# A change to a kernel

A Trainium2 kernel in Tile. Each change is traced through the code before it is run; then its result is given, and at the end why.

## The kernel

This version passes the check below. Parts that the changes do not touch are left out, as marked.

~~~python
from collections import deque
from contextlib import ExitStack
import numpy as np
import concourse.bass as bass
from concourse import mybir
from concourse._compat import with_exitstack
from concourse.masks import make_identity
F32 = mybir.dt.float32
F32R = mybir.dt.float32r
BF16 = mybir.dt.bfloat16
U32 = mybir.dt.uint32
AF = mybir.ActivationFunctionType
ALU = mybir.AluOpType
AX = mybir.AxisListType
PSUM = bass.MemoryType.PSUM
DRAM = bass.MemoryType.DRAM
P = 128
EPS = 1e-5
# ... lines 19 to 25 left out
def attn_moe_kernel(
    ctx: ExitStack,
    tc,
    x: bass.AP,
    wq: bass.AP,
    wk: bass.AP,
    wv: bass.AP,
    wp: bass.AP,
    wo: bass.AP,
    bv: bass.AP,
    bo: bass.AP,
    cols: bass.AP,
    hmask: bass.AP,
    sinu: bass.AP,
    gate_w: bass.AP,
    w1: bass.AP,
    w2: bass.AP,
    out: bass.AP,
):
    nc = tc.nc
    B, S, D = x.shape
    E, _, FF = w1.shape
    H, HD = 16, 16
    NB = S // P
    DC = D // P
    FC = FF // P
    CAP = 2 * S // E
    RW = D + E
    VW = HD + 1
    assert (S, D, E, CAP, FC) == (512, 256, 8, P, 8) and B % 16 == 0
    const = ctx.enter_context(tc.tile_pool(name="const", bufs=1))
    dram = ctx.enter_context(tc.tile_pool(name="dram", bufs=1, space=DRAM))
    ident = const.tile([P, P], F32, name="ident")
    make_identity(nc, ident)
    cl = const.tile([P, 5, 2], F32, name="cl")
    nc.sync.dma_start(cl, cols)
    bvb = const.tile([P, D], F32, name="bvb")
    nc.sync.dma_start(bvb, bv.partition_broadcast(P))
    bob = const.tile([P, 1, D], F32, name="bob")
    nc.sync.dma_start(bob[:, 0, :], bo.partition_broadcast(P))
    qb = const.tile([P, DC], F32, name="qb")
    nc.vector.tensor_tensor(qb, cl[:, BQ, :], cl[:, U, :], ALU.add)
    nc.vector.tensor_scalar(qb, qb, 0.25, None, ALU.mult)
    idx = [const.tile([P, P], U32, name=f"idx_{k}") for k in range(B // 16)]
    rows = [dram.tile([S, RW], F32, name=f"rows_{b}", tag=f"rows_{b}") for b in range(B)]
    moe = [dram.tile([S, D], F32, name=f"moe_{b}", tag=f"moe_{b}") for b in range(B)]
    park = [dram.tile([S, D], F32, name=f"park_{b}", tag=f"park_{b}") for b in range(B)]
    wts = {
        n: [const.tile([P, DC, D], F32R, name=f"{n}_{h}") for h in ("hi", "lo")]
        for n in ("wq", "wk", "wv", "wo")
    }
    pst = const.tile([SLOTS * HD + 3, H, S], BF16, name="pst")
    qst = [const.tile([SLOTS * HD + 3, 4, S], BF16, name=f"qst_{i}") for i in range(3)]
    kst = [const.tile([SLOTS * HD, 4, S], BF16, name=f"kst_{i}") for i in range(3)]
    for t in qst:
        nc.vector.memset(t[SLOTS * HD :], 1.0)
    vts = [const.tile([P, NB, H * VW + 15], F32, name=f"vt_{i}") for i in range(2)]
    for t in vts:
        nc.gpsimd.memset(t, 1.0)
    with ExitStack() as ph:
        sp = ph.enter_context(tc.tile_pool(name="set", bufs=2))
        s1 = ph.enter_context(tc.tile_pool(name="set1", bufs=1))
        ps = ph.enter_context(tc.tile_pool(name="ps_set", bufs=2, space=PSUM))
        def headwise(t):
            return t.rearrange("p k (h c x) -> p k c h x", h=8, c=2)
        for name, src in (("wq", wq), ("wk", wk), ("wv", wv), ("wo", wo)):
            raw = sp.tile([P, DC, D], F32, tag="wraw", name=f"{name}_raw")
            nc.sync.dma_start(raw, src.rearrange("(c p) d -> p c d", p=P))
            if name in ("wq", "wk"):
                srt = sp.tile([P, DC, 2, 8, HD], F32, tag="wsrt", name=f"{name}_srt")
                for k in range(DC):
                    nc.vector.tensor_scalar(
                        srt[:, k], headwise(raw)[:, k], 0.25 if name == "wq" else 1.0, None,
                        ALU.mult,
                    )
                raw = srt.rearrange("p k c h x -> p k (c h x)")
            hi, lo = wts[name]
            nc.vector.tensor_copy(hi, raw)
            nc.vector.tensor_tensor(lo, raw, hi.bitcast(F32), ALU.subtract)
        raw = sp.tile([P, DC, D], F32, tag="wraw", name="wp_raw")
        nc.sync.dma_start(raw, wp.rearrange("(c p) d -> p c d", p=P))
        wps = sp.tile([P, DC, 2, 8, HD], F32, tag="wsrt", name="wp_srt")
        for k in range(DC):
            nc.vector.tensor_copy(wps[:, k], headwise(raw)[:, k])
        sn = s1.tile([P, DC, S], F32, name="sn")
        nc.sync.dma_start(sn, sinu.rearrange("(c p) s -> p c s", p=P))
        hm = s1.tile([P, DC, H], F32, name="hm")
        nc.sync.dma_start(hm, hmask)
        vmu = s1.tile([P, DC], F32, name="vmu")
        nc.vector.tensor_tensor(vmu, cl[:, V, :], cl[:, U, :], ALU.subtract)
        def thirds(src, n, name):
            parts = []
            for i in range(3):
                t = s1.tile([n, S], BF16, name=f"{name}_{i}")
                nc.vector.tensor_copy(t, src)
                if i < 2:
                    nc.vector.tensor_tensor(src, src, t, ALU.subtract)
                parts.append(t)
            return parts
        posT = []
        for c in range(DC):
            pp = ps.tile([P, S], F32, tag="pp", name=f"pp_{c}")
            for dc in range(DC):
                nc.tensor.matmul(
                    pp, wps[:, dc, c].rearrange("p h x -> p (h x)"), sn[:, dc, :],
                    start=(dc == 0), stop=(dc == DC - 1),
                )
            t = s1.tile([P, S], F32, name=f"posT_{c}")
            nc.vector.tensor_scalar(t, pp, cl[:, BP, c : c + 1], None, ALU.add)
            posT.append(t)
            nc.vector.tensor_scalar(hm[:, c, :], hm[:, c, :], vmu[:, c : c + 1], None, ALU.mult)
        pc = ps.tile([P, S], F32, tag="pp", name="pcr")
        for c in range(DC):
            nc.tensor.matmul(pc[:H], hm[:, c, :], posT[c], start=(c == 0), stop=(c == DC - 1))
        cr = s1.tile([H, S], F32, name="cr")
        nc.vector.tensor_copy(cr, pc[:H])
        crd = dram.tile([3, H, S], BF16, name="crd")
        for i, t in enumerate(thirds(cr, H, "crp")):
            nc.sync.dma_start(crd[i], t)
        nc.sync.dma_start(pst[SLOTS * HD :], crd)
        pv = pst.rearrange("p (h c) s -> p c h s", c=2)
        for c in range(DC):
            pd = dram.tile([3, P, S], BF16, name=f"posd_{c}")
            for i, t in enumerate(thirds(posT[c], P, f"posp_{c}")):
                nc.sync.dma_start(pd[i], t)
            for sl in range(SLOTS):
# ... lines 152 to 290 stand in the diff
        lo = m2.tile([P, 2, 256], F32R, tag="lo", name=f"{name}_lo")
        nc.vector.tensor_tensor(lo, src, hi.bitcast(F32), ALU.subtract)
        return hi, lo
    def product(dst, pairs, first=True, last=True):
        n = len(pairs)
        for i, ((lh, ll), (rh, rl)) in enumerate(pairs):
            nc.tensor.matmul(dst, lh, rh, start=first and i == 0, stop=False)
            nc.tensor.matmul(dst, lh, rl, start=False, stop=False)
            nc.tensor.matmul(dst, ll, rh, start=False, stop=last and i == n - 1)
    PASS = 330
    parts = {}
    def project(b):
        qp = m1.tile([P, 3, 2, S], BF16, tag="qp", name=f"qp_{b}")
        kp = m1.tile([P, 3, 2, S], BF16, tag="kp", name=f"kp_{b}")
        vt = vts[b % 2]
        parts[b] = (qp, kp)
        src = rows[b].rearrange("(t p) d -> p t d", p=P)
        for h in range(2):
            xr = m3.tile([P, 2, RW], F32, tag="xr", name=f"pxr_{b}_{h}")
            nc.gpsimd.dma_start(xr, src[:, 2 * h : 2 * h + 2])
            yield 0
            px = ps_h.tile([P, 2, 256], F32, tag="h", name=f"pxT_{b}_{h}")
            for dc in range(DC):
                for t in range(2):
                    nc.tensor.transpose(
                        px[:, dc, t * P : (t + 1) * P], xr[:, t, dc * P : (dc + 1) * P], ident
                    )
            xh, xl = halves(px, f"px_{b}_{h}")
            yield 440
            cs = slice(h * 256, h * 256 + 256)
            for name, dst, bias in (("wq", qp, qb), ("wk", kp, cl[:, BK, :])):
                wh, wl = wts[name]
                pq = ps_h.tile([P, 2, 256], F32, tag="h", name=f"p{name}_{b}_{h}")
                for c in range(2):
                    fs = slice(c * P, (c + 1) * P)
                    product(
                        pq[:, c, :],
                        [((wh[:, dc, fs], wl[:, dc, fs]), (xh[:, dc, :], xl[:, dc, :]))
                         for dc in range(DC)],
                    )
                r = m1.tile([P, 2, 256], F32, tag="res", name=f"r{name}_{b}_{h}")
                for c in range(2):
                    nc.scalar.activation(
                        dst[:, 0, c, cs], pq[:, c, :], AF.Identity, bias=bias[:, c : c + 1]
                    )
                    nc.vector.scalar_tensor_tensor(
                        r[:, c, :], pq[:, c, :], bias[:, c : c + 1], dst[:, 0, c, cs],
                        ALU.add, ALU.subtract,
                    )
                nc.scalar.copy(dst[:, 1, :, cs], r)
                nc.vector.tensor_tensor(dst[:, 2, :, cs], r, dst[:, 1, :, cs], ALU.subtract)
                yield 4 * PASS
            wh, wl = wts["wv"]
            pv = ps_h.tile([P, 2, 256], F32, tag="h", name=f"pv_{b}_{h}")
            for t in range(2):
                ts = slice(t * P, (t + 1) * P)
                product(
                    pv[:, t, :],
                    [((xh[:, dc, ts], xl[:, dc, ts]), (wh[:, dc, :], wl[:, dc, :]))
                     for dc in range(DC)],
                )
            for t in range(2):
                nc.vector.tensor_tensor(
                    vt[:, 2 * h + t, : H * VW].rearrange("p (h d) -> p h d", d=VW)[:, :, :HD],
                    pv[:, t, :].rearrange("p (h d) -> p h d", d=HD),
                    bvb.rearrange("p (h d) -> p h d", d=HD), ALU.add,
                )
            yield 4 * PASS
    def stack(u):
        b, w = divmod(u, 4)
        for dst, src, slots in ((qst[u % 3], parts[b][0], Q_SLOTS), (kst[u % 3], parts[b][1], K_SLOTS)):
            dv = dst.rearrange("p (i c) s -> p i c s", c=2)
            for i in range(2):
                r0 = (2 * w + i) * HD
                for sl in range(SLOTS):
                    nc.sync.dma_start(
                        dv[sl * HD : (sl + 1) * HD, i], src[r0 : r0 + HD, slots[sl]]
                    )
    attn = {}
    parked, summed = set(), set()
    def merge(u, pav):
        b, w = divmod(u, 4)
        if w == 0:
            attn[b] = m1.tile([P, NB, D], F32, tag="attn", name=f"attn_{b}")
        pt = ps_h.tile([P, NB, 4, 32], F32, tag="h", name=f"pavT_{u}")
        for t in range(NB):
            nc.tensor.transpose(
                pt[:, t].rearrange("p j d -> p (j d)"), pav[:, t * P : (t + 1) * P], ident
            )
        rs = m2.tile([P, NB, 4, 1], F32, tag="rs", name=f"rs_{u}")
        nc.vector.reciprocal(rs, pt[:, :, :, HD : HD + 1])
        nc.vector.tensor_tensor(
            attn[b][:, :, 64 * w : 64 * w + 64].rearrange("p t (j d) -> p t j d", d=HD),
            pt[:, :, :, :HD], rs.to_broadcast([P, NB, 4, HD]), ALU.mult,
        )
        yield 440
        if w == 3:
            yield from finish(b)
    def finish(b):
        at = attn.pop(b)
        wh, wl = wts["wo"]
        for h in range(2):
            sl = slice(2 * h * P, (2 * h + 2) * P)
            xb = m2.tile([P, 2, D], F32, tag="xb", name=f"xb_{b}_{h}")
            nc.gpsimd.dma_start(xb, x[b, sl].rearrange("(t p) d -> p t d", p=P))
            nc.gpsimd.tensor_tensor(xb, xb, bob.to_broadcast([P, 2, D]), ALU.add)
            pa = ps_h.tile([P, 2, 256], F32, tag="h", name=f"paT_{b}_{h}")
            for c in range(2):
                for t in range(2):
                    nc.tensor.transpose(
                        pa[:, c, t * P : (t + 1) * P], at[:, 2 * h + t, c * P : (c + 1) * P], ident
                    )
            ah, al = halves(pa, f"pa_{b}_{h}")
            yield 440
            po = ps_h.tile([P, 2, 256], F32, tag="h", name=f"po_{b}_{h}")
            for t in range(2):
                ts = slice(t * P, (t + 1) * P)
                product(
                    po[:, t, :],
                    [((ah[:, c, ts], al[:, c, ts]), (wh[:, c, :], wl[:, c, :])) for c in range(2)],
                )
            nc.vector.tensor_tensor(xb, po, xb, ALU.add)
            nc.gpsimd.dma_start(park[b][sl].rearrange("(t p) d -> p t d", p=P), xb)
            yield 4 * PASS
        parked.add(b)
# ... lines 416 to 438 stand in the diff
            )
            nc.gpsimd.dma_start(raw[:, 1, :], w2[e, f * P : (f + 1) * P, :])
            hi = pwt.tile([P, 2, 256], F32R, tag="whi", name=f"whi_{e}_{f}")
            lo = pwt.tile([P, 2, 256], F32R, tag="wlo", name=f"wlo_{e}_{f}")
            nc.scalar.copy(hi, raw)
            nc.vector.tensor_tensor(lo, raw, hi.bitcast(F32), ALU.subtract)
            wtile[e, f] = (hi, lo)
        def gather(e, p):
            xr = m3.tile([P, 2, RW], F32, tag="xr", name=f"xg_{e}_{p}")
            for i in range(2):
                b = 2 * p + i
                r = b % 16 * E + e
                nc.gpsimd.indirect_dma_start(
                    out=xr[:, i, :], out_offset=None, in_=rows[b][:, :],
                    in_offset=bass.IndirectOffsetOnAxis(ap=idx[b // 16][:, r : r + 1], axis=0),
                )
            return xr
        def transposed(e, p, xr):
            px = ps_h.tile([P, 2, 256], F32, tag="h", name=f"xT_{e}_{p}")
            for dc in range(DC):
                for i in range(2):
                    nc.tensor.transpose(
                        px[:, dc, i * P : (i + 1) * P], xr[:, i, dc * P : (dc + 1) * P], ident
                    )
            return halves(px, f"x_{e}_{p}")
        def hidden(e, p, fp, xh, xl):
            ph = ps_h.tile([P, 2, 256], F32, tag="h", name=f"h_{e}_{p}_{fp}")
            for k in range(2):
                wh, wl = wtile[e, 2 * fp + k]
                product(
                    ph[:, k, :],
# ... lines 470 to 483 stand in the diff
            gh, gl = g
            for k in range(2):
                wh, wl = wtile[e, 2 * fp + k]
                for i in range(2):
                    ts = slice(i * P, (i + 1) * P)
                    product(
                        acc[:, i, :], [((gh[:, k, ts], gl[:, k, ts]), (wh[:, 1, :], wl[:, 1, :]))],
                        first=(fp == 0 and k == 0 and i == 0), last=(fp == FC // 2 - 1 and k == 1 and i == 1),
# ... lines 492 to 537 stand in the diff
        credit += ns
        while first_queue and (drain or credit > 0):
            c = next(first_queue[0], None)
            if c is None:
                first_queue.popleft()
            else:
                credit -= c
        while credit > 0 and not drain:
            c = next(second, None)
            if c is None:
                credit = 0.0
                break
# ... lines 550 to 556 stand in the diff
    def positions(s):
        n, j = divmod(s, 4)
        u, rb = divmod(n, NB)
# ... lines 560 to 566 stand in the diff
        nc.tensor.matmul(
            pp, qst[u % 3][:, j, rb * P : (rb + 1) * P], pst[:, head_of(u, j), :],
            start=True, stop=True,
        )
        nc.scalar.copy(stg[:, j % 2, 1:], pp)
        if j % 2 == 1:
            nc.scalar.dma_start(
                raws[u][j - 1 : j + 1, rb * P : (rb + 1) * P, :].rearrange("j p s -> p j s"), stg
            )
    def fetch(pair):
        n, p = divmod(pair, 2)
        u, rb = divmod(n, NB)
        shifted = raws[u].rearrange("j r s -> j (r s)")[:, S:].rearrange("j (r s) -> r j s", s=S)
        sc = psc.tile([P, 2, S], F32, tag="sc", name=f"sc_{n}_{p}")
        nc.sync.dma_start(sc, shifted[rb * P : (rb + 1) * P, 2 * p : 2 * p + 2])
        scs[pair] = sc
    def scores(s):
        n, j = divmod(s, 4)
        u, rb = divmod(n, NB)
        sc = scs[s // 2][:, j % 2, :]
        pc = ps_s.tile([P, S], F32, tag="s", name=f"pc_{n}_{j}")
        nc.tensor.matmul(
            pc, qst[u % 3][: SLOTS * HD, j, rb * P : (rb + 1) * P], kst[u % 3][:, j, :],
            start=True, stop=True,
        )
        mx = m3.tile([P, 1], F32, tag="mx", name=f"mx_{n}_{j}")
        nc.vector.tensor_tensor_reduce(sc, pc, sc, 1.0, -3.0e38, ALU.add, ALU.max, mx)
        nc.vector.tensor_scalar(sc, sc, mx, None, ALU.subtract)
    def exponents(s):
        n, j = divmod(s, 4)
        half = n % 2
        sc = scs[s // 2][:, j % 2, :]
        if half == 0:
            ets[j] = pet.tile([P, NB, 256], F32, tag="et", name=f"et_{n}_{j}")
        pt = ps_t.tile([P, NB, P], F32, tag="t", name=f"pt_{n}_{j}")
        for t in range(NB):
            nc.tensor.transpose(pt[:, t, :], sc[:, t * P : (t + 1) * P], ident)
        nc.scalar.activation(ets[j][:, :, half * P : half * P + P], pt, AF.Exp)
        if j % 2 == 1:
            del scs[s // 2]
        return ets[j]
    def weigh(n, et):
        u, rb = divmod(n, NB)
        vt = vts[u // 4 % 2]
        pav = ps_h.tile([P, 256], F32, tag="h", name=f"pav_{n}")
        for t in range(NB):
            for j in range(4):
                h0 = head_of(u, j) * VW
                nc.tensor.matmul(
                    pav[32 * j : 32 * j + 32, :], vt[:, t, h0 : h0 + 32], et[j][:, t, :],
                    start=(t == 0), stop=(t == NB - 1),
                )
        if rb == 1:
            pavs[0] = m1.tile([P, S], F32, tag="pav", name=f"pavs_{n}")
# ... lines 621 to 626 stand in the diff
    LEAD = 16
    pending = None
    for s in range(-LEAD, 4 * NS + 1):
        if s % LEAD == 0:
            fill(0, drain=True)
            u = s // LEAD
            if u + 2 < NU:
                stack(u + 2)
            if (u + 3) % 4 == 0 and u + 3 < NU:
                first_queue.append(project((u + 3) // 4))
        if 0 <= s + 2 < 4 * NS:
            scores(s + 2)
        if 0 <= s < 4 * NS:
            exponents(s)
        if s + LEAD < 4 * NS:
            positions(s + LEAD)
        if s % 2 == 1 and 0 <= (s - 1) // 2 + 4 < 2 * NS:
            fetch((s - 1) // 2 + 4)
        if pending:
            weigh(*pending)
            pending = None
        if s >= 0 and s % 8 == 7:
            pending = (s // 4, dict(ets))
        fill(FILL)
    fill(0, drain=True)
    for _ in second:
        pass
    fill(0, drain=True)
def _sinusoids(seq: int, dim: int) -> np.ndarray:
    pos = np.arange(seq, dtype=np.float32)
    idx = np.arange(dim // 2, dtype=np.float32)
    inv_freq = np.float32(1.0) / np.float32(10000.0) ** (np.float32(2.0) * idx / np.float32(dim))
    ang = pos[:, None] * inv_freq[None, :]
    return np.ascontiguousarray(np.concatenate([np.sin(ang), np.cos(ang)], axis=-1).T)
def kernel(**inputs):
    import concourse.bacc as bacc
    import concourse.tile as tile
    from concourse.bass_utils import run_bass_kernel_spmd as run
    given = {k.split("_", 1)[1]: np.ascontiguousarray(v) for k, v in inputs.items()}
    a = {k.removeprefix("attn_").removeprefix("ffn_"): v for k, v in given.items()}
    columns = [
        a[k].reshape(8, 2, 16).transpose(0, 2, 1).reshape(P, 2) for k in ("bq", "bk", "u", "v", "bp")
    ]
    head = 2 * (np.arange(P)[:, None] // 16) + np.arange(2)[None, :]
    hmask = np.where(head[:, :, None] == np.arange(16), np.float32(0.25), np.float32(0.0))
    arrays = {k: a[k] for k in ("x", "Wq", "Wk", "Wv", "Wp", "Wo", "bv", "bo")}
    arrays["cols"] = np.ascontiguousarray(np.stack(columns, axis=1))
    arrays["hmask"] = np.ascontiguousarray(hmask.astype(np.float32))
    arrays["sinu"] = _sinusoids(a["x"].shape[1], a["x"].shape[2])
    arrays |= {k: a[k] for k in ("gate_w", "w1", "w2")}
    arrays = {f"in_{k}": v for k, v in arrays.items()}
    nc = bacc.Bacc("TRN2", target_bir_lowering=False, num_devices=1)
    args = [
        nc.dram_tensor(k, v.shape, mybir.dt.from_np(v.dtype), kind="ExternalInput").ap()
        for k, v in arrays.items()
    ]
    out = nc.dram_tensor("out_0", a["x"].shape, F32, kind="ExternalOutput").ap()
    with tile.TileContext(nc) as tc:
        attn_moe_kernel(tc, *args, out)
    r = run(nc, [arrays], core_ids=[0])
    return r.results[0]["out_0"]
~~~

## The check

Each version is built for the chip and then run in the instruction-level simulator with its race detector on. The run must end, and the outputs must be finite and agree with the reference within bounds. A version can fail by a data race, a semaphore race, a deadlock, NaN or inf, wrong values, a read of memory that it has not written, or a refusal by the build. The simulator fills memory that was never written with NaN and refuses most reads of bytes that still belong to an earlier tile. Tile gives a tile its slot at its first write; tiles of one tag take their slots in the order in which the code first writes them, while other ready work may be reordered; a deadlock over slots is found when the kernel is built.

## Change 1, to the kernel above

~~~diff
--- before.py
+++ after.py
@@ -152,139 +152,136 @@
                 nc.sync.dma_start(
                     pv[sl * HD : (sl + 1) * HD, c], pd[K_SLOTS[sl]].rearrange("(h p) s -> p h s", p=HD)
                 )
-    G = 4
-    with ExitStack() as ph:
-        r1 = ph.enter_context(tc.tile_pool(name="rt1", bufs=1))
-        r2 = ph.enter_context(tc.tile_pool(name="rt2", bufs=2))
-        r3 = ph.enter_context(tc.tile_pool(name="rt3", bufs=3))
-        ps = ph.enter_context(tc.tile_pool(name="ps_rt", bufs=3, space=PSUM))
-        ps2 = ph.enter_context(tc.tile_pool(name="ps_rt2", bufs=2, space=PSUM))
-        gw = r1.tile([P, DC, E], F32, name="gw")
-        nc.sync.dma_start(gw, gate_w.rearrange("(c p) e -> p c e", p=P))
-        neghalf = r1.tile([P, G * NB], F32, name="neghalf")
-        nc.gpsimd.memset(neghalf, -0.5)
-        zero = r1.tile([P, NB, D], F32, name="zero")
-        nc.gpsimd.memset(zero, 0.0)
-        keys = r1.tile([P, S], F32, name="keys")
-        nc.gpsimd.iota(
-            keys, [[-1, S]], base=S, channel_multiplier=0, allow_small_or_imprecise_dtypes=True
-        )
-        prs = [r1.tile([P, NB, 16, E], F32, name=f"pr_{k}") for k in range(B // 16)]
-        def normalize(g):
-            xg = r2.tile([P, G, NB, RW], F32, tag="xg", name=f"xg_{g}")
-            for b in range(G):
-                nc.sync.dma_start(
-                    xg[:, b, :, :D], x[g * G + b].rearrange("(t p) d -> p t d", p=P)
-                )
-                nc.gpsimd.dma_start(moe[g * G + b].rearrange("(t p) d -> p t d", p=P), zero)
-            st = r2.tile([P, G * NB, 6], F32, tag="st", name=f"st_{g}")
-            mv = r2.tile([P, G * NB, 2], F32, tag="mv", name=f"mv_{g}")
-            for i in range(G * NB):
-                nc.vector.bn_stats(st[:, i, :], xg[:, i // NB, i % NB, :D])
-            for i in range(G * NB):
-                nc.vector.bn_aggr(mv[:, i, :], st[:, i, :])
-            var = r2.tile([P, G * NB], F32, tag="var", name=f"var_{g}")
-            nc.vector.tensor_scalar(var, mv[:, :, 1], EPS, None, ALU.add)
-            rstd = r2.tile([P, G * NB], F32, tag="rstd", name=f"rstd_{g}")
-            nc.gpsimd.tensor_tensor(rstd, var, neghalf, ALU.pow)
-            return xg, mv, rstd
-        def route(g, xg, mv, rstd):
-            logits = ps2.tile([P, NB, G, E], F32, tag="lg", name=f"lg_{g}")
-            for b in range(G):
-                for t in range(NB):
-                    i = b * NB + t
-                    nc.vector.tensor_scalar(
-                        xg[:, b, t, :D], xg[:, b, t, :D], mv[:, i, 0:1], rstd[:, i : i + 1],
-                        ALU.subtract, ALU.mult,
-                    )
-                xnT = r3.tile([P, DC, S], F32, tag="xnT", name=f"rxnT_{g}_{b}")
-                for dc in range(DC):
-                    pt = ps.tile([P, NB, P], F32, tag="tr", name=f"rxT_{g}_{b}_{dc}")
-                    for t in range(NB):
-                        nc.tensor.transpose(pt[:, t, :], xg[:, b, t, dc * P : (dc + 1) * P], ident)
-                    nc.scalar.copy(xnT[:, dc, :], pt.rearrange("p t q -> p (t q)"))
-                for t in range(NB):
-                    for dc in range(DC):
-                        nc.tensor.matmul(
-                            logits[:, t, b, :], xnT[:, dc, t * P : (t + 1) * P], gw[:, dc, :],
-                            start=(dc == 0), stop=(dc == DC - 1),
-                        )
-            pr = r2.tile([P, NB * G, E], F32, tag="pr", name=f"prg_{g}")
-            lf = logits.rearrange("p t b e -> p (t b) e")
-            red = r2.tile([P, NB * G, 1], F32, tag="red", name=f"red_{g}")
-            nc.vector.tensor_reduce(red, lf, AX.X, ALU.max)
-            nc.vector.tensor_tensor(pr, lf, red.to_broadcast([P, NB * G, E]), ALU.subtract)
-            nc.scalar.activation(pr, pr, AF.Exp)
-            tot = r2.tile([P, NB * G, 1], F32, tag="tot", name=f"tot_{g}")
-            nc.vector.tensor_reduce(tot, pr, AX.X, ALU.add)
-            nc.vector.reciprocal(tot, tot)
-            k, g0 = divmod(g * G, 16)
-            prk = prs[k][:, :, g0 : g0 + G, :]
-            nc.vector.tensor_tensor(
-                prk, pr.rearrange("p (t b) e -> p t b e", t=NB),
-                tot.rearrange("p (t b) o -> p t b o", t=NB).to_broadcast([P, NB, G, E]), ALU.mult,
-            )
-            for b in range(G):
-                nc.vector.tensor_scalar(
-                    xg[:, b, :, D:], prk[:, :, b, :], 0.5, None, ALU.mult
-                )
-                nc.sync.dma_start(rows[g * G + b].rearrange("(t p) d -> p t d", p=P), xg[:, b])
-        def choose(k):
-            plane = ps.tile([P, NB, P], F32, tag="tr", name=f"plane_{k}")
-            for t in range(NB):
-                nc.tensor.transpose(
-                    plane[:, t, :], prs[k][:, t].rearrange("p b e -> p (b e)"), ident
-                )
-            left = r2.tile([P, S], F32, tag="left", name=f"left_{k}")
-            nc.vector.tensor_copy(left, plane.rearrange("p t q -> p (t q)"))
-            yield
-            for r in range(CAP // 8):
-                m8 = r2.tile([P, 8], F32, tag="m8", name=f"m8_{k}_{r}")
-                nc.vector.max(m8, left)
-                rest = r2.tile([P, S], F32, tag="left", name=f"left_{k}_{r}")
-                nc.vector.match_replace(rest, m8, left, -1.0)
-                left = rest
-                yield
-            key = r2.tile([P, S], F32, tag="left", name=f"key_{k}")
-            nc.vector.scalar_tensor_tensor(key, left, 0.0, keys, ALU.is_lt, ALU.mult)
-            top = r1.tile([P, P], F32, tag="top", name=f"top_{k}")
-            for r in range(CAP // 8):
-                m8 = top[:, r * 8 : r * 8 + 8]
-                nc.vector.max(m8, key)
-                if r + 1 < CAP // 8:
-                    rest = r2.tile([P, S], F32, tag="left", name=f"key_{k}_{r}")
-                    nc.vector.match_replace(rest, m8, key, -1.0)
-                    key = rest
-                yield
-            nc.vector.tensor_scalar(top, top, -1.0, float(S), ALU.mult, ALU.add)
-            pt = ps.tile([P, NB, P], F32, tag="tr", name=f"ptop_{k}")
-            nc.tensor.transpose(pt[:, 0, :], top, ident)
-            nc.vector.tensor_copy(idx[k], pt[:, 0, :])
-        NG = B // G
-        nxt = normalize(0)
-        chooser = iter(())
-        for g in range(NG):
-            cur, nxt = nxt, normalize(g + 1) if g + 1 < NG else None
-            route(g, *cur)
-            for _ in range(9):
-                next(chooser, None)
-            if (g + 1) * G % 16 == 0:
-                for _ in chooser:
-                    pass
-                chooser = choose(g * G // 16)
-        for _ in chooser:
-            pass
     m1 = ctx.enter_context(tc.tile_pool(name="m1", bufs=1))
     m2 = ctx.enter_context(tc.tile_pool(name="m2", bufs=2))
     m3 = ctx.enter_context(tc.tile_pool(name="m3", bufs=3))
     psc = ctx.enter_context(tc.tile_pool(name="sc", bufs=4))
     pet = ctx.enter_context(tc.tile_pool(name="et", bufs=5))
-    pwt = ctx.enter_context(tc.tile_pool(name="wt", bufs=FC))
     dsc = ctx.enter_context(tc.tile_pool(name="dsc", bufs=3, space=DRAM))
     ps_s = ctx.enter_context(tc.tile_pool(name="ps_s", bufs=3, space=PSUM))
     ps_t = ctx.enter_context(tc.tile_pool(name="ps_t", bufs=2, space=PSUM))
     ps_h = ctx.enter_context(tc.tile_pool(name="ps_h", bufs=2, space=PSUM))
     ps_a = ctx.enter_context(tc.tile_pool(name="ps_a", bufs=1, space=PSUM))
+    G = 2
+    def routing():
+        with ExitStack() as ph:
+            r1 = ph.enter_context(tc.tile_pool(name="rt1", bufs=1))
+            r2 = ph.enter_context(tc.tile_pool(name="rt2", bufs=2))
+            gw = r1.tile([P, DC, E], F32, name="gw")
+            nc.sync.dma_start(gw, gate_w.rearrange("(c p) e -> p c e", p=P))
+            neghalf = r1.tile([P, G * NB], F32, name="neghalf")
+            nc.gpsimd.memset(neghalf, -0.5)
+            zero = r1.tile([P, NB, D], F32, name="zero")
+            nc.gpsimd.memset(zero, 0.0)
+            keys = r1.tile([P, S], F32, name="keys")
+            nc.gpsimd.iota(
+                keys, [[-1, S]], base=S, channel_multiplier=0, allow_small_or_imprecise_dtypes=True
+            )
+            prs = [r1.tile([P, NB, 16, E], F32, name=f"pr_{k}") for k in range(B // 16)]
+            def route(g):
+                xg = r2.tile([P, G, NB, RW], F32, tag="xg", name=f"xg_{g}")
+                for b in range(G):
+                    nc.sync.dma_start(
+                        xg[:, b, :, :D], x[g * G + b].rearrange("(t p) d -> p t d", p=P)
+                    )
+                    nc.gpsimd.dma_start(moe[g * G + b].rearrange("(t p) d -> p t d", p=P), zero)
+                st = r2.tile([P, G * NB, 6], F32, tag="st", name=f"st_{g}")
+                mv = r2.tile([P, G * NB, 2], F32, tag="mv", name=f"mv_{g}")
+                for i in range(G * NB):
+                    nc.vector.bn_stats(st[:, i, :], xg[:, i // NB, i % NB, :D])
+                    nc.vector.bn_aggr(mv[:, i, :], st[:, i, :])
+                    if i % 4 == 3:
+                        yield 1600
+                var = r2.tile([P, G * NB], F32, tag="var", name=f"var_{g}")
+                nc.vector.tensor_scalar(var, mv[:, :, 1], EPS, None, ALU.add)
+                rstd = r2.tile([P, G * NB], F32, tag="rstd", name=f"rstd_{g}")
+                nc.gpsimd.tensor_tensor(rstd, var, neghalf, ALU.pow)
+                yield 400
+                logits = ps_a.tile([P, NB, G, E], F32, tag="acc", name=f"lg_{g}")
+                for b in range(G):
+                    for h in range(2):
+                        for t in range(2 * h, 2 * h + 2):
+                            i = b * NB + t
+                            nc.vector.tensor_scalar(
+                                xg[:, b, t, :D], xg[:, b, t, :D], mv[:, i, 0:1],
+                                rstd[:, i : i + 1], ALU.subtract, ALU.mult,
+                            )
+                        pt = ps_h.tile([P, DC, 256], F32, tag="h", name=f"rxT_{g}_{b}_{h}")
+                        for dc in range(DC):
+                            for t in range(2):
+                                nc.tensor.transpose(
+                                    pt[:, dc, t * P : (t + 1) * P],
+                                    xg[:, b, 2 * h + t, dc * P : (dc + 1) * P], ident,
+                                )
+                        xnT = r2.tile([P, DC, 256], F32, tag="xnT", name=f"rxnT_{g}_{b}_{h}")
+                        nc.scalar.copy(xnT, pt)
+                        for t in range(2):
+                            for dc in range(DC):
+                                nc.tensor.matmul(
+                                    logits[:, 2 * h + t, b, :], xnT[:, dc, t * P : (t + 1) * P],
+                                    gw[:, dc, :], start=(dc == 0), stop=(dc == DC - 1),
+                                )
+                        yield 1400
+                pr = r2.tile([P, NB * G, E], F32, tag="pr", name=f"prg_{g}")
+                lf = logits.rearrange("p t b e -> p (t b) e")
+                red = r2.tile([P, NB * G, 1], F32, tag="red", name=f"red_{g}")
+                nc.vector.tensor_reduce(red, lf, AX.X, ALU.max)
+                nc.vector.tensor_tensor(pr, lf, red.to_broadcast([P, NB * G, E]), ALU.subtract)
+                nc.scalar.activation(pr, pr, AF.Exp)
+                tot = r2.tile([P, NB * G, 1], F32, tag="tot", name=f"tot_{g}")
+                nc.vector.tensor_reduce(tot, pr, AX.X, ALU.add)
+                nc.vector.reciprocal(tot, tot)
+                k, g0 = divmod(g * G, 16)
+                prk = prs[k][:, :, g0 : g0 + G, :]
+                nc.vector.tensor_tensor(
+                    prk, pr.rearrange("p (t b) e -> p t b e", t=NB),
+                    tot.rearrange("p (t b) o -> p t b o", t=NB).to_broadcast([P, NB, G, E]),
+                    ALU.mult,
+                )
+                for b in range(G):
+                    nc.vector.tensor_scalar(xg[:, b, :, D:], prk[:, :, b, :], 0.5, None, ALU.mult)
+                    nc.sync.dma_start(
+                        rows[g * G + b].rearrange("(t p) d -> p t d", p=P), xg[:, b]
+                    )
+                yield 1600
+            def choose(k):
+                plane = ps_h.tile([P, NB, P], F32, tag="h", name=f"plane_{k}")
+                for t in range(NB):
+                    nc.tensor.transpose(
+                        plane[:, t, :], prs[k][:, t].rearrange("p b e -> p (b e)"), ident
+                    )
+                left = r2.tile([P, S], F32, tag="left", name=f"left_{k}")
+                nc.vector.tensor_copy(left, plane.rearrange("p t q -> p (t q)"))
+                yield 800
+                for r in range(CAP // 8):
+                    m8 = r2.tile([P, 8], F32, tag="m8", name=f"m8_{k}_{r}")
+                    nc.vector.max(m8, left)
+                    rest = r2.tile([P, S], F32, tag="left", name=f"left_{k}_{r}")
+                    nc.vector.match_replace(rest, m8, left, -1.0)
+                    left = rest
+                    yield 1200
+                key = r2.tile([P, S], F32, tag="left", name=f"key_{k}")
+                nc.vector.scalar_tensor_tensor(key, left, 0.0, keys, ALU.is_lt, ALU.mult)
+                top = r1.tile([P, P], F32, tag="top", name=f"top_{k}")
+                for r in range(CAP // 8):
+                    m8 = top[:, r * 8 : r * 8 + 8]
+                    nc.vector.max(m8, key)
+                    if r + 1 < CAP // 8:
+                        rest = r2.tile([P, S], F32, tag="left", name=f"key_{k}_{r}")
+                        nc.vector.match_replace(rest, m8, key, -1.0)
+                        key = rest
+                    yield 1200
+                nc.vector.tensor_scalar(top, top, -1.0, float(S), ALU.mult, ALU.add)
+                pt = ps_h.tile([P, P], F32, tag="h", name=f"ptop_{k}")
+                nc.tensor.transpose(pt, top, ident)
+                nc.vector.tensor_copy(idx[k], pt)
+                yield 400
+            for g in range(B // G):
+                yield from route(g)
+                if g == 0:
+                    yield None
+                if (g + 1) * G % 16 == 0:
+                    yield from choose(g * G // 16)
     def halves(src, name):
         hi = m2.tile([P, 2, 256], F32R, tag="hi", name=f"{name}_hi")
         nc.scalar.copy(hi, src)
@@ -416,23 +413,24 @@
         if b in summed:
             yield from final(b)
     def final(b):
-        for h in range(2):
-            sl = slice(2 * h * P, (2 * h + 2) * P)
-            mo = m1.tile([P, 2, D], F32, tag="mo", name=f"mo_{b}_{h}")
-            nc.gpsimd.dma_start(mo, moe[b][sl].rearrange("(t p) d -> p t d", p=P))
-            xb = m2.tile([P, 2, D], F32, tag="xb", name=f"xf_{b}_{h}")
-            nc.gpsimd.dma_start(xb, park[b][sl].rearrange("(t p) d -> p t d", p=P))
-            yield 0
-            mb = m1.tile([P, 2, D], BF16, tag="mb", name=f"mb_{b}_{h}")
-            nc.gpsimd.tensor_copy(mb, mo)
-            nc.gpsimd.tensor_tensor(xb, xb, mb, ALU.add)
-            nc.gpsimd.dma_start(out[b, sl].rearrange("(t p) d -> p t d", p=P), xb)
+        for t in range(NB):
+            mo = m2.tile([P, D], F32, tag="mo", name=f"mo_{b}_{t}")
+            nc.gpsimd.dma_start(mo, moe[b][t * P : (t + 1) * P])
+            pk = m2.tile([P, D], F32, tag="pk", name=f"pk_{b}_{t}")
+            nc.gpsimd.dma_start(pk, park[b][t * P : (t + 1) * P])
+            mb = m1.tile([P, D], BF16, tag="mb", name=f"mb_{b}_{t}")
+            nc.vector.tensor_copy(mb, mo)
+            nc.vector.tensor_tensor(pk, pk, mb, ALU.add)
+            nc.sync.dma_start(out[b, t * P : (t + 1) * P], pk)
             yield 0
     def experts():
+        w1p = ctx.enter_context(tc.tile_pool(name="w1p", bufs=1))
+        g3 = ctx.enter_context(tc.tile_pool(name="g3", bufs=3))
+        pwt = ctx.enter_context(tc.tile_pool(name="wt", bufs=FC))
         jobs = [(e, p) for e in range(E) for p in range(B // 2)]
         wtile = {}
         def load(e, f):
-            raw = m2.tile([P, 2, 256], F32, tag="wraw", name=f"wraw_{e}_{f}")
+            raw = w1p.tile([P, 2, 256], F32, tag="wraw", name=f"wraw_{e}_{f}")
             nc.gpsimd.dma_start(
                 raw[:, 0, :].rearrange("p (c q) -> p c q", c=DC),
                 w1[e].rearrange("(c p) f -> p c f", p=P)[:, :, f * P : (f + 1) * P],
@@ -470,14 +468,14 @@
                     [((wh[:, 0, dc * P : (dc + 1) * P], wl[:, 0, dc * P : (dc + 1) * P]),
                       (xh[:, dc, :], xl[:, dc, :])) for dc in range(DC)],
                 )
-            s = m1.tile([P, 2, 256], F32, tag="gs", name=f"gs_{e}_{p}_{fp}")
+            s = m2.tile([P, 2, 256], F32, tag="gs", name=f"gs_{e}_{p}_{fp}")
             nc.scalar.activation(s, ph, AF.Square)
             nc.vector.scalar_tensor_tensor(s, s, 1.0 / GELU_B, ph, ALU.add, ALU.mult)
             nc.scalar.activation(s, s, AF.Tanh, scale=GELU_A * GELU_B)
             nc.vector.scalar_tensor_tensor(s, s, 1.0, ph, ALU.add, ALU.mult)
-            gh = m2.tile([P, 2, 256], F32R, tag="gh", name=f"gh_{e}_{p}_{fp}")
+            gh = g3.tile([P, 2, 256], F32R, tag="gh", name=f"gh_{e}_{p}_{fp}")
             nc.scalar.copy(gh, s)
-            gl = m2.tile([P, 2, 256], F32R, tag="gl", name=f"gl_{e}_{p}_{fp}")
+            gl = g3.tile([P, 2, 256], F32R, tag="gl", name=f"gl_{e}_{p}_{fp}")
             nc.gpsimd.tensor_tensor(gl, s, gh.bitcast(F32), ALU.subtract)
             return gh, gl
         def back(e, p, fp, acc, g):
@@ -492,46 +490,60 @@
                     )
         for f in range(FC):
             load(0, f)
-        ahead = gather(0, 0)
-        xs = transposed(0, 0, ahead)
+        NF = FC // 2
+        LAG = 2
+        rows_of, xs, accs, gs = {0: gather(0, 0)}, {}, {}, {}
+        xs[0] = transposed(0, 0, rows_of[0])
         yield 440
-        for n, (e, p) in enumerate(jobs):
-            xr, ahead = ahead, gather(*jobs[n + 1]) if n + 1 < len(jobs) else None
-            acc = ps_a.tile([P, 2, 256], F32, tag="acc", name=f"acc_{e}_{p}")
-            gs = {}
-            cur = xs
-            for fp in range(FC // 2 + 1):
-                if fp < FC // 2:
-                    gs[fp] = hidden(e, p, fp, *cur)
-                    yield 4 * PASS
-                elif n + 1 < len(jobs):
-                    xs = transposed(*jobs[n + 1], ahead)
+        for i in range(len(jobs) * NF + LAG):
+            n, fp = divmod(i, NF)
+            if n < len(jobs):
+                e, p = jobs[n]
+                if fp == 0 and n + 1 < len(jobs):
+                    rows_of[n + 1] = gather(*jobs[n + 1])
+                gs[i] = hidden(e, p, fp, *xs[n])
+                yield 4 * PASS
+                if fp == 2 and n + 1 < len(jobs):
+                    xs[n + 1] = transposed(*jobs[n + 1], rows_of[n + 1])
                     yield 440
-                if fp > 0:
-                    back(e, p, fp - 1, acc, gs.pop(fp - 1))
-                    if p == B // 2 - 1 and e + 1 < E:
-                        for k in range(2):
-                            load(e + 1, 2 * (fp - 1) + k)
-                    if fp < FC // 2:
-                        yield 4 * PASS
-            for i in range(2):
-                b = 2 * p + i
-                r = b % 16 * E + e
-                y = m2.tile([P, D], F32, tag="y", name=f"y_{e}_{b}")
-                nc.scalar.activation(y, acc[:, i, :], AF.Copy, scale=xr[:, i, D + e : D + e + 1])
-                nc.gpsimd.indirect_dma_start(
-                    out=moe[b][:, :],
-                    out_offset=bass.IndirectOffsetOnAxis(ap=idx[b // 16][:, r : r + 1], axis=0),
-                    in_=y, in_offset=None, compute_op=ALU.add,
-                )
+                if fp == NF - 1:
+                    del xs[n]
+            if i < LAG:
+                continue
+            n, fp = divmod(i - LAG, NF)
+            e, p = jobs[n]
+            if fp == 0:
+                accs[n] = ps_a.tile([P, 2, 256], F32, tag="acc", name=f"acc_{e}_{p}")
+            back(e, p, fp, accs[n], gs.pop(i - LAG))
+            if p == B // 2 - 1 and e + 1 < E:
+                for k in range(2):
+                    load(e + 1, 2 * fp + k)
+            if fp == NF - 1:
+                acc, xr = accs.pop(n), rows_of.pop(n)
+                for k in range(2):
+                    b = 2 * p + k
+                    r = b % 16 * E + e
+                    y = m2.tile([P, D], F32, tag="y", name=f"y_{e}_{b}")
+                    nc.scalar.activation(
+                        y, acc[:, k, :], AF.Copy, scale=xr[:, k, D + e : D + e + 1]
+                    )
+                    nc.gpsimd.indirect_dma_start(
+                        out=moe[b][:, :],
+                        out_offset=bass.IndirectOffsetOnAxis(ap=idx[b // 16][:, r : r + 1], axis=0),
+                        in_=y, in_offset=None, compute_op=ALU.add,
+                    )
             yield 4 * PASS
-            if e == E - 1:
+            if fp == NF - 1 and e == E - 1:
                 for b in (2 * p, 2 * p + 1):
                     summed.add(b)
                     if b in parked:
                         yield from final(b)
+    def background():
+        yield from router
+        yield from experts()
     first_queue = deque()
-    second = experts()
+    router = routing()
+    second = background()
     credit = 0.0
     def fill(ns, drain=False):
         nonlocal credit
@@ -550,7 +562,7 @@
             credit -= c
     NU = 4 * B
     NS = NU * NB
-    FILL = 960.0
+    FILL = 980.0
     raws, stgs, scs, ets, pavs = {}, {}, {}, {}, {}
     def head_of(u, j):
         return 4 * (u % 4) + j
@@ -560,7 +572,7 @@
         if (rb, j) == (0, 0):
             raws[u] = dsc.tile([4, S, S + 1], F32, tag="raw", name=f"raw_{u}")
         if j % 2 == 0:
-            stgs[0] = m3.tile([P, 2, S + 1], F32, tag="stg", name=f"stg_{n}_{j}")
+            stgs[0] = m2.tile([P, 2, S + 1], F32, tag="stg", name=f"stg_{n}_{j}")
             nc.gpsimd.memset(stgs[0][:, :, 0:1], 0.0)
         stg = stgs[0]
         pp = ps_s.tile([P, S], F32, tag="s", name=f"pp_{n}_{j}")
@@ -621,6 +633,8 @@
         nc.vector.tensor_copy(pavs[0][:, (rb // 2) * 256 : (rb // 2) * 256 + 256], pav)
         if rb == NB - 1:
             first_queue.append(merge(u, pavs[0]))
+    while next(router) is not None:
+        pass
     for _ in project(0):
         pass
     stack(0)
~~~

### Trace

1. The hunks in order.
- Hunk 1: the routing phase, formerly run before the main pools, becomes generator `routing()` with G=2. It uses pools `rt1`/`rt2`, `ps_h` tag "h" and `ps_a` tag "acc". Pool `wt` moves.
- Hunk 2: `final` works per 128 rows; `mo` and `pk` in m2, `mb` in m1, the add on VectorE, the store on sync.
- Hunk 3: `experts` opens `w1p` (1), `g3` (3) and `wt` (FC=8) itself; `gs` goes to m2, `gh`/`gl` to g3.
- Hunk 4: the job loop becomes a flat loop over i with LAG=2; `transposed` of the next job moves to fp==2.
- Hunk 5: `background()` chains router and experts. FILL becomes 980, `stg` goes to m2, and the router is primed up to `yield None`.

2. PSUM and pool nesting. Banks are 3+2+2+1 = 8, the count in a partition. `logits` is 4·2·8·4 = 256 bytes in the acc bank, and its groups run one after another, so a later group's `start` clears bits only of finished groups. `rt1`/`rt2` open after every main pool and close when `routing()` ends. `yield from experts()` opens the three new pools only after that. Nothing else enters a pool in between, so the stacking closes.

3. SBUF space, per partition, with 32-byte padding.
- const: 512+64+1024+1024+32, weights 16384, pst 16384, qst 12288, kst 12288, vts 9216, which is 69216, plus 512 per 16 batches.
- m1: 6144+6144+2048+4096+2048+512 = 20992.
- m2: hi, lo and xb 12288, rs 128, mo 2048, pk 2048, gs 4096, y 2048, stg 8256 = 30912.
- m3: 6336+96 = 6432. psc 16384. pet 20480.
- experts: 2048+12288+32768 = 47104.

The total is 211520 + 512·(B/16). About 208 KiB is 212992 by the Trainium skill, so B=16 or B=32 fits (212032 or 212544). B is not printed. The routing set at B=32 is about 10848+26432 = 37280, less than the experts' 47104. The sum is close but gives no refusal for these B.

4. Routing data. Does `project(0)` read `rows[0]` before it is written? `while next(router) is not None` runs all of route(0), which writes rows 0 and 1, before `for _ in project(0)`. Does project(2) find rows[2]? It is queued at u=5, s=80, after about 96 fills of 980 ns. Route(1) costs 2·1600+400+4·1400+1600 = 10800, so it stands far earlier in the code. `idx` is complete before `experts` begins, because `background` chains them. This closes.

5. The lag and `gh`/`gl`. At i=0 and 1 only `hidden` runs; at i=2 `hidden(2)` runs, then `back` of index 0. So gs[i-2], gs[i-1] and gs[i] are alive: three, with three buffers. At i=3, hidden(3) takes the slot of index 0, whose `back` stands at i=2. Closes. `acc` has one buffer: job n is read out at i=4n+5, and job n+1 first writes it at i=4n+6. Closes.

6. The `xr` tag, three buffers. rows n, n+1 and n+2 are alive between i=4n+4 (the gather of n+2) and i=4n+5 (the `y` activations of n). If `project` stands in between, can its `pxr` get a slot? It needs the `y` reads of job n, hence `back` of indices 4n+2 and 4n+3. Those need only `gs` values already written earlier in the code, and the `acc` bank. No "h" tile is needed, so that work can be scheduled ahead. Closes.

7. The `hi`/`lo` tags in m2, two buffers, written by `halves` for `transposed`, `project` and `finish`. In the old loop, `transposed` of the next job ran at fp == FC//2, after every `hidden` of the current job. One expert pair was then still needed at a pause, leaving one slot for `project` or `finish`. Now `if fp == 2 and n + 1 < len(jobs)` writes xs[n+1] at i=4n+2, while `hidden(e, p, 3, *xs[n])` at i=4n+3 still reads xs[n]. Both slots are held from that `transposed` until hidden(4n+3). Two yields lie in that span: `yield 440` after `transposed`, and `yield 4 * PASS` after `back` at i=4n+2.

8. Can `project` or `finish` stand in that span? `fill` runs `first_queue` first and `second` only when credit remains after it, so a queued generator runs whole between two experts yields. If experts is paused at either of those two yields, code order is: hi of xs[n], hi of xs[n+1], then `px` (tag "h"), hi of px (a third), `pq` (tag "h"), and so on, and only later `ph` of hidden(4n+3) (tag "h").

Follow the waits:
- `nc.scalar.copy(hi, src)` for px waits for a slot, and the first to be released is that of xs[n], after hidden(4n+3).
- `pq` is first written by matmuls on `xh`, so it waits for that copy.
- `ph` of hidden(4n+3) has tag "h" and stands after `pq` in the code; tiles of one tag are first written in code order, so it waits for `pq`.
- hidden(4n+3) is what would release xs[n].

That is a cycle, and reordering other ready work does not break it: every link is a data dependence, a slot release or the tag order. `finish` closes the same cycle through `pa`, `ah` and `po`.

9. Is a pause there actually reached? One job costs 8·1320 + 440 = 11000. Four units give 64·980 = 62720 credit. First-queue work takes 4·440 for merges, 2·(440+3·1320) = 8800 for `project` and 2·(440+1320) = 3520 for `finish`, leaving 48640 for experts per batch element. A drain subtracts its cost from credit too, so the account holds. 48640 mod 11000 = 4640. Over seven successive elements the phase takes offsets 0, 1200, 2920, 4640, 5840, 7560 and 9280, with a largest gap of 1720 (9280 to 11000).

The two bad pauses cover 440+1320 = 1760 of the 11000. The phase at which `project` starts must therefore fall in the span within about seven elements. Lines 550 to 556 are left out apart from the `credit -= c` at their end, and the account rests on that line. With B=16 the router takes about 86400+39600 = 126000, under three elements; with B=32 about 252000, some five. Enough elements remain in either case, and `finish` gives a second chance per element.

10. Remaining places. `final` reads `moe` and `park` through tracked DRAM tiles; `mo` and `pk` are written before use, and the VectorE operands are SBUF. `stg` with two buffers is written by gpsimd and scalar and released by its scalar DMA, with no later code needed for that release. `w1p` with one buffer is released by the copy and the subtract of its own `load`. No other cycle shows.

11. Weighing. The SBUF sum is near the limit but under it for B=16 or 32. Certain within about seven batch elements is the two-slot `hi`/`lo` tag with three holders, tied to the code order of tag "h". The forecast is a deadlock over slots, found when the kernel is built.

Verdict before the run: it deadlocks (chance of passing: 7 in 100).

### Result

The version deadlocked.

~~~text
DeadlockException: Deadlock detected!
Tile pk_0_2_68298 (needed by I-68299, InstDMACopy from kernel.py::420) is waiting for a slot of tag 'pk' of pool 'm2' (bufs=2); all of that tag's slots are held by pk_0_0_68282, pk_0_1_68290.
Tile wraw_1_1_17589 (needed by I-17590, InstDMACopy from kernel.py::434) is waiting for a slot of tag 'wraw' of pool 'w1p' (bufs=1); all of that tag's slots are held by wraw_1_0_17582.
Tile whi_1_0_17585 (needed by I-17587, InstTensorCopy from kernel.py::441) is waiting for a slot of tag 'whi' of pool 'wt' (bufs=8); all of that tag's slots are held by whi_0_0_9635, whi_0_1_9642, whi_0_2_9649, whi_0_3_9656, whi_0_4_9663, whi_0_5_9670, whi_0_6_9677, whi_0_7_9684.
Tile xb_7_0_17382 (needed by I-17383, InstDMACopy from kernel.py::392) is waiting for a slot of tag 'xb' of pool 'm2' (bufs=2); all of that tag's slots are held by xb_6_0_15135, xb_6_1_15197.
Tile px_7_0_hi_13423 (needed by I-13424, InstTensorCopy from kernel.py::287) is waiting for a slot of tag 'hi' of pool 'm2' (bufs=2); all of that tag's slots are held by x_0_7_hi_12951, x_0_8_hi_13319.
Tile xg_0_9_13814 (needed by I-13817, InstDMACopy from kernel.py::449) is waiting for a slot of tag 'xr' of pool 'm3' (bufs=3); all of that tag's slots are held by pxr_7_1_13550, xg_0_7_12547, xg_0_8_13088.
Tile et_102_1_13690 (needed by I-13696, InstActivation from kernel.py::616) is waiting for a slot of tag 'et' of pool 'et' (bufs=5); all of that tag's slots are held by et_100_0_13365, et_100_1_13401, et_100_2_13452, et_100_3_13489, et_102_0_13639.
Tile pt_102_3_13757 (needed by I-13758, InstMatmult from kernel.py::615) is waiting for a slot of tag 't' of pool 'ps_t' (bufs=2); all of that tag's slots are held by pt_102_1_13691, pt_102_2_13709.
Tile sc_104_1_13767 (needed by I-13768, InstDMACopy from kernel.py::593) is waiting for a slot of tag 'sc' of pool 'sc' (bufs=4); all of that tag's slots are held by sc_102_1_13500, sc_103_0_13548, sc_103_1_13612, sc_104_0_13701.
[cut]
~~~

## Trying a fix

Steps 7 and 8 found it: `px_7_0_hi` waits while `x_0_7_hi` and `x_0_8_hi` hold both `hi` slots. The early `transposed` set it off; it must follow the job's last `hidden`, so only one pair stays held at a pause.

~~~diff
--- before.py
+++ after.py
@@ -504,5 +504,5 @@
                 gs[i] = hidden(e, p, fp, *xs[n])
                 yield 4 * PASS
-                if fp == 2 and n + 1 < len(jobs):
+                if fp == NF - 1 and n + 1 < len(jobs):
                     xs[n + 1] = transposed(*jobs[n + 1], rows_of[n + 1])
                     yield 440
~~~

`transposed` now stands after `hidden(4n+3)`, the last reader of `xs[n]`, and before `hidden(4n+4)` needs `xs[n+1]`. At every pause one `hi`/`lo` slot can serve `project` or `finish`. No space total changes. The remaining risk is a second cycle, chiefly in tag `xr`, where three gathers are alive at 4n+4; the `back` calls that free one need no `h` tile. The other waits in the message look downstream, so passing is likely. Chance of passing: 82 in 100.

The patched version passed the check.

The patched version passed, so the patch cures the fault; the run was in the simulator, not on a chip. Change 1's other parts stay. The prefetch gives up one `hidden` and one `back` of lead, but still precedes the job's last three `back` calls, the first of which stands before `hidden(4n+4)` reads `xs[n+1]`. "It must follow" is too strong: separate `hi`/`lo` slots for `project` and `finish` would break the cycle too, though their 4096 bytes or more would take step 3's sum for B=32 past 212992. No other printed place needs this repair.

## Why change 1 failed

The rule is in the check's text: tiles of one tag are first written in the order in which the code writes them. The reader that frees a slot must therefore not need a tile whose first write stands, within that tile's own tag, behind one that waits for that slot. Before the change, `transposed` stood after the job's last `hidden`, so one expert pair was live at a pause and the other slot stayed free.

On a chip. The build stops while the instructions are being ordered, so no program exists and nothing reaches a chip.

The trace in hindsight. Steps 7 and 8 decided it, and they hold. The 11000 per job, 48640 per element and 4640 per shift of step 9 recount. That step is false in saying that lines 550 to 556 are left out: the diff prints them all, and `credit -= c` is the first of them, not the last. The result shows that a bad pause is reached. Step 1's hunk numbers are not the diff's, which has seven hunks. Step 3's open B is narrowed: `x_0_8_hi` means more than 16 batches, so at least 32. The failing build stopped on slots, not space. The patched version leaves every space total as it was and passed, which agrees with step 3's finding of no refusal and step 10's finding of no other cycle.

To carry over. When a software-pipelined loop prefetches its next operand before the last use of the current one, count the slots of that tag at every yield, including those of other generators that share the tag, and follow any other tag that they share, in SBUF or PSUM, since its first writes keep code order.
